# A change to a kernel

A Trainium2 kernel in Tile for eight cores. Each change is traced through the code before it is run; then its result is given, and at the end why.

## The inputs

From the reference program:

~~~python
kernel_name = 'mk_adaln_d1_jaxref_r4_396dff'
~~~

The reference program's inputs, by name, type and shape, before any split over the cores:

~~~text
L0_attn_x: bfloat16 [4, 1024, 256]
L0_attn_Wq: bfloat16 [256, 256]
L0_attn_bq: bfloat16 [256]
L0_attn_Wk: bfloat16 [256, 256]
L0_attn_bk: bfloat16 [256]
L0_attn_Wv: bfloat16 [256, 256]
L0_attn_bv: bfloat16 [256]
L0_attn_Wo: bfloat16 [256, 256]
L0_attn_bo: bfloat16 [256]
L0_ffn_wf: bfloat16 [256, 256]
L0_ffn_uf: bfloat16 [256, 256]
L0_ffn_bf: bfloat16 [256]
L0_ffn_wi: bfloat16 [256, 256]
L0_ffn_ui: bfloat16 [256, 256]
L0_ffn_bi: bfloat16 [256]
L0_ffn_wc: bfloat16 [256, 256]
L0_ffn_uc: bfloat16 [256, 256]
L0_ffn_bc: bfloat16 [256]
L0_ffn_wo: bfloat16 [256, 256]
L0_ffn_uo: bfloat16 [256, 256]
L0_ffn_bo: bfloat16 [256]
L0_ffn_in_c: bfloat16 [256]
L0_c: bfloat16 [4, 256]
L0_wmod: bfloat16 [256, 1536]
~~~

## The kernel

This version passes the check below.

~~~python
from concourse import mybir
import concourse.bass as bass
from concourse.masks import make_identity
F32 = mybir.dt.float32
BF = mybir.dt.bfloat16
ACT = mybir.ActivationFunctionType
ALU = mybir.AluOpType
AX = mybir.AxisListType
ET = mybir.EngineType
GROUPS = [list(range(8))]
EPS = 1e-5
SHIFT = 1.7 / 12.8
R_MIN, R_MAX = 1e-30, 1e28
ENGS = {ET.PE, ET.Activation, ET.DVE, ET.SP, ET.Pool}
def input_shard_spec():
    ab = ("core_a", "core_b")
    return {
        "L0_attn_x": (ab, None, None),
        "L0_c": (ab, None),
        "L0_attn_Wq": ("hbm", None),
        "L0_attn_Wk": ("hbm", None),
        "L0_attn_Wv": ("hbm", None),
        "L0_attn_bq": ("hbm",),
        "L0_attn_bv": ("hbm",),
    }
def flat(ap):
    n = len(ap.shape)
    names = " ".join("abcdef"[: n - 1])
    return ap.rearrange(f"p {names} -> p ({names})")
def kernel(tc, ins, outs):
    nc = tc.nc
    with (
        tc.sbuf_pool(name="const", bufs=1) as cp,
        tc.sbuf_pool(name="stage", bufs=2) as stp,
        tc.sbuf_pool(name="probs", bufs=4) as pp,
        tc.sbuf_pool(name="ph2", bufs=2) as p2,
        tc.psum_pool(name="psS", bufs=2) as psS,
        tc.psum_pool(name="psA", bufs=2) as psA,
        tc.psum_pool(name="psW", bufs=2) as psW,
    ):
        with tc.manual_schedule(engines=ENGS):
            miss, repeat = body(tc, nc, ins, outs[0], cp, stp, pp, p2, psS, psA, psW)
        redo = nc.values_load(miss[0:1, 0:1], min_val=0, max_val=1)
        with tc.If(redo > 0):
            repeat()
def body(tc, nc, ins, out, cp, stp, pp, p2, psS, psA, psW):
    x_d = ins["L0_attn_x"]
    row = lambda nm: ins[nm].rearrange("(o f) -> o f", o=1)
    xt = cp.tile([128, 8, 256], BF, name="xt")
    c_row = cp.tile([1, 256], BF, name="c_row")
    wmod = cp.tile([128, 2, 1536], BF, name="wmod")
    wmod_d = ins["L0_wmod"].rearrange("(k p) f -> p k f", p=128)
    wraw = {nm: cp.tile([128, 256], BF, name=f"{nm}_raw") for nm in ("Wk", "Wq", "Wv")}
    bq_row = cp.tile([1, 2, 4, 32], BF, name="bq_row")
    bvp = cp.tile([128, 128], BF, name="bvp")
    nc.vector.memset(bq_row[:], 0.0)
    def load_x(t, n):
        nc.sync.dma_start(out=xt[:, t : t + n, :], in_=x_d[0, 128 * t : 128 * (t + n), :].rearrange("(t p) f -> p t f", p=128))
    load_x(0, 2)
    nc.scalar.dma_start(out=c_row[:], in_=ins["L0_c"][:, :])
    load_x(2, 2)
    nc.scalar.dma_start(out=wmod[:, :, 0:512], in_=wmod_d[:, :, 0:512])
    nc.sync.dma_start(out=wraw["Wk"][:], in_=ins["L0_attn_Wk"][:, :])
    nc.sync.dma_start(out=wraw["Wq"][:], in_=ins["L0_attn_Wq"][:, :])
    nc.sync.dma_start(out=wraw["Wv"][:], in_=ins["L0_attn_Wv"][:, :])
    nc.sync.dma_start(
        out=bq_row[:, :, :, 0:16],
        in_=ins["L0_attn_bq"].rearrange("(o g j i) -> o g j i", o=1, g=2, j=4),
    )
    load_x(4, 4)
    nc.sync.dma_start(out=bvp[:], in_=row("L0_attn_bv").broadcast_to([128, 128]))
    xs2 = cp.tile([64, 2, 8, 256], BF, name="xs2")
    nc.sync.dma_start(out=xs2[:], in_=x_d[0, :, :].rearrange("(i s p) f -> p i s f", i=2, s=8))
    nc.sync.dma_start(out=wmod[:, :, 512:1536], in_=wmod_d[:, :, 512:1536])
    wo_a = cp.tile([128, 2, 256], BF, name="wo_a")
    nc.sync.dma_start(out=wo_a[:], in_=ins["L0_attn_Wo"].rearrange("(c p) f -> p c f", p=128))
    boB = cp.tile([4, 256], BF, name="boB")
    nc.sync.dma_start(out=boB[:], in_=row("L0_attn_bo").broadcast_to([4, 256]))
    wf_raw = {}
    for nm in ("wi", "wc", "wf", "wo", "ui", "uc", "uf", "uo"):
        w = cp.tile([128, 2, 256], BF, name=f"{nm}_raw")
        nc.sync.dma_start(out=w[:], in_=ins["L0_ffn_" + nm].rearrange("(c p) f -> p c f", p=128))
        wf_raw[nm] = w
    frow = cp.tile([128, 4, 256], BF, name="frow")
    inc_row = cp.tile([1, 256], BF, name="inc_row")
    ident = cp.tile([128, 128], BF, name="ident")
    make_identity(nc, ident[:])
    mhalf = cp.tile([128, 8], F32, name="mhalf")
    nc.gpsimd.memset(mhalf[:], -0.5)
    ones = cp.tile([128, 128], BF, name="ones")
    nc.vector.memset(ones[:], 1.0)
    wz = cp.tile([128, 512], BF, name="wz")
    nc.vector.memset(wz[:], 0.0)
    selmask = cp.tile([128, 128], BF, name="selmask")
    nc.vector.memset(selmask[:], 0.0)
    kmask = cp.tile([128, 2], F32, name="kmask")
    nc.vector.memset(kmask[:], 0.0)
    for j in range(4):
        nc.vector.memset(selmask[32 * j : 32 * j + 16, 32 * j + 16 : 32 * j + 17], -SHIFT)
        nc.vector.memset(kmask[32 * j : 32 * j + 32, j % 2 : j % 2 + 1], 1.0)
    wT = {nm: cp.tile([128, 2, 2, 4, 32], BF, name=f"{nm}T") for nm in ("Wk", "Wq")}
    nc.vector.memset(wT["Wk"][:], 0.0)
    nc.vector.memset(wT["Wq"][:], 0.0)
    attZ = [cp.tile([128, 1088], BF, name=f"attZ{i}") for i in range(2)]
    for a in attZ:
        nc.vector.memset(a[:], 0.0)
    nc.vector.memset(frow[:], 0.0)
    gpad = cp.tile([128, 2, 256], BF, name="gpad")
    boga = cp.tile([128, 256], BF, name="boga")
    nc.vector.memset(gpad[:], 0.0)
    nc.vector.memset(boga[:], 0.0)
    th = cp.tile([1, 256], F32, name="th")
    nc.scalar.activation(th[:], c_row[:], ACT.Tanh, scale=0.5)
    sil = cp.tile([1, 256], BF, name="sil")
    hc = cp.tile([1, 256], F32, name="hc")
    nc.scalar.activation(hc[:], c_row[:], ACT.Copy, scale=0.5)
    nc.vector.scalar_tensor_tensor(sil[:], th[:], 1.0, hc[:], op0=ALU.add, op1=ALU.mult)
    krow = cp.tile([128, 1], F32, name="krow")
    xn = cp.tile([128, 8, 256], BF, name="xn")
    hT = [cp.tile([128, 1024], BF, name=f"hT{d}") for d in range(2)]
    st = cp.tile([128, 8, 6], F32, name="st")
    mv = cp.tile([128, 8, 2], F32, name="mv")
    rs = cp.tile([128, 8], F32, name="rs")
    modA = cp.tile([128, 4], F32, name="modA")
    def ln_stats(p):
        for t in (2 * p, 2 * p + 1):
            nc.vector.bn_stats(st[:, t, :], xt[:, t, :])
        for t in (2 * p, 2 * p + 1):
            nc.vector.bn_aggr(mv[:, t, :], st[:, t, :])
        r = rs[:, 2 * p : 2 * p + 2]
        nc.vector.tensor_scalar(r, mv[:, 2 * p : 2 * p + 2, 1], EPS, None, op0=ALU.add)
        nc.gpsimd.tensor_tensor(r, r, mhalf[:, 0:2], op=ALU.pow)
    def ln_apply(p, eng=nc.vector):
        for t in (2 * p, 2 * p + 1):
            eng.tensor_scalar(xn[:, t, :], xt[:, t, :], mv[:, t, 0:1], rs[:, t : t + 1], op0=ALU.subtract, op1=ALU.mult)
    def h_transpose(p, pool, tag, act=False):
        if act:
            pts = [pool.tile([128, 2, 128], BF, name=tag)[:] for _ in range(2)]
        else:
            one = pool.tile([128, 2, 2, 128], BF, name=tag)
            pts = [one[:, 0], one[:, 1]]
        for d in range(2):
            for t in range(2):
                nc.tensor.transpose(pts[d][:, t, :], xn[:, 2 * p + t, 128 * d : 128 * d + 128], ident[:])
        for d in range(2):
            pt = pts[d]
            dst = hT[d][:, 256 * p : 256 * p + 256]
            if act and d == 0:
                nc.scalar.activation(dst, flat(pt), ACT.Identity, scale=modA[:, 2 + d : 3 + d], bias=modA[:, d : d + 1])
            else:
                nc.vector.tensor_scalar(dst, flat(pt), modA[:, 2 + d : 3 + d], modA[:, d : d + 1], op0=ALU.mult, op1=ALU.add)
    def warm(n):
        ps = psS.tile([128, 2, 512], F32, name="S")
        for _ in range(n):
            nc.tensor.matmul(ps[:, 0, :], lhsT=ones[:], rhs=wz[:], start=True, stop=True)
    warm(7)
    ps = psA.tile([128, 512], F32, name="acc")
    for k in range(2):
        nc.tensor.matmul(ps[:, k : k + 1], lhsT=sil[0:1, 128 * k : 128 * k + 128], rhs=ones[0:1, 0:1], start=True, stop=True)
    scT = cp.tile([128, 2], BF, name="scT")
    nc.scalar.activation(scT[:], ps[:, 0:2], ACT.Copy)
    warm(2)
    ln_stats(0)
    ln_stats(1)
    nc.vector.reduce_sum(krow[:], ident[:, 16:128:32], axis=AX.X)
    ln_apply(0)
    ln_apply(1)
    ps = psA.tile([128, 512], F32, name="acc")
    for m in range(4):
        for k in range(2):
            nc.tensor.matmul(ps[:, m : m + 1], lhsT=wmod[:, k, 128 * m : 128 * m + 128], rhs=scT[:, k : k + 1], start=(k == 0), stop=(k == 1))
    nc.scalar.activation(modA[:, 0:2], ps[:, 0:2], ACT.Copy)
    nc.scalar.activation(modA[:, 2:4], ps[:, 2:4], ACT.Copy, bias=1.0)
    awk = cp.tile([128, 2, 2, 4, 32], BF, name="awk")
    def turn_w(nm):
        pt = psW.tile([128, 2, 128], BF, name="w")
        for d in range(2):
            nc.tensor.transpose(pt[:, d, :], wraw[nm][:, 128 * d : 128 * d + 128], ident[:])
        src = pt[:].rearrange("p d (g j i) -> p g d j i", g=2, j=4)
        for d in range(2):
            nc.scalar.activation(wT[nm][:, :, d, :, 0:16], src[:, :, d], ACT.Copy)
    turn_w("Wk")
    nc.scalar.activation(awk[:], wT["Wk"][:], ACT.Abs)
    warm(2)
    h_transpose(0, psA, "acc", act=True)
    turn_w("Wq")
    wvT = cp.tile([128, 2, 128], BF, name="wvT")
    pt = psS.tile([128, 2, 128], BF, name="S")
    for d in range(2):
        nc.tensor.transpose(pt[:, d, :], wraw["Wv"][:, 128 * d : 128 * d + 128], ident[:])
    nc.vector.tensor_copy(wvT[:], pt[:])
    warm(1)
    h_transpose(1, psA, "acc", act=True)
    ps = psW.tile([128, 512], F32, name="w")
    for g in range(2):
        nc.tensor.matmul(ps[:, 2 + g : 3 + g], lhsT=bq_row[0:1, g].rearrange("o j i -> o (j i)"), rhs=ones[0:1, 0:1], start=True, stop=True)
    for g in range(2):
        for d in range(2):
            nc.tensor.matmul(ps[:, g : g + 1], lhsT=awk[:, g, d].rearrange("p j i -> p (j i)"), rhs=ones[:, 0:1], start=(d == 0), stop=(d == 1))
    kb = cp.tile([128, 4], F32, name="kb")
    nc.vector.tensor_copy(kb[:], ps[:, 0:4])
    bqc = kb[:, 2:4]
    bq4 = cp.tile([128, 2], F32, name="bq4")
    nc.vector.tensor_scalar(bq4[:], bqc, 0.25, None, op0=ALU.mult)
    sel = cp.tile([128, 2, 128], BF, name="sel")
    for g in range(2):
        nc.vector.tensor_scalar(sel[:, g, :], selmask[:], kb[:, g : g + 1], None, op0=ALU.mult)
    kX = [cp.tile([128, 1024], BF, name=f"kX{g}") for g in range(2)]
    qX = [cp.tile([128, 1024], BF, name=f"qX{g}") for g in range(2)]
    kZ = [cp.tile([128, 1024], BF, name=f"kZ{pr}") for pr in range(4)]
    vaug = cp.tile([128, 8, 8, 17], BF, name="vaug")
    nc.gpsimd.memset(vaug[:, :, :, 16:17], 1.0)
    rowmask = cp.tile([128, 1], F32, name="rowmask")
    def wcol(nm, g, d):
        return wT[nm][:, g, d].rearrange("p j i -> p (j i)")
    def k_proj(g, lh, pool, tag):
        pk = pool.tile([128, 512], F32, name=tag)
        for d in range(2):
            nc.tensor.matmul(pk[:], lhsT=wcol("Wk", g, d), rhs=hT[d][:, 512 * lh : 512 * lh + 512], start=(d == 0), stop=(d == 1))
        return pk
    def k_evac(g, lh, pk):
        nc.vector.tensor_scalar(kX[g][:, 512 * lh : 512 * lh + 512], pk[:], krow[:], None, op0=ALU.add)
    def k_mask(pr, lh, eng=nc.vector):
        sl = slice(512 * lh, 512 * lh + 512)
        eng.tensor_scalar(kZ[pr][:, sl], kX[pr // 2][:, sl], kmask[:, pr % 2 : pr % 2 + 1], None, op0=ALU.mult)
    def q_proj(g, qb, pool, tag, act=False):
        pq = pool.tile([128, 512], F32, name=tag)
        sl = slice(512 * qb, 512 * qb + 512)
        for d in range(2):
            nc.tensor.matmul(pq[:], lhsT=wcol("Wq", g, d), rhs=hT[d][:, sl], start=(d == 0), stop=(d == 1))
        yield 1
        aq = stp.tile([128, 512], BF, name="aq")
        if act:
            nc.scalar.activation(aq[:], pq[:], ACT.Abs, bias=bqc[:, g : g + 1])
        else:
            ab = stp.tile([128, 512], BF, name="aqb")
            nc.vector.tensor_scalar(ab[:], pq[:], bqc[:, g : g + 1], None, op0=ALU.add)
            nc.vector.scalar_tensor_tensor(aq[:], ab[:], -1.0, ab[:], op0=ALU.mult, op1=ALU.max)
        yield 1
        nc.tensor.matmul(pq[:], lhsT=sel[:, g, :], rhs=aq[:], start=False, stop=True, skip_group_check=True)
        if act and g == 0:
            nc.scalar.activation(qX[g][:, sl], pq[:], ACT.Identity, scale=0.25, bias=bq4[:, g : g + 1])
        else:
            nc.vector.tensor_scalar(qX[g][:, sl], pq[:], bqc[:, g : g + 1], 0.25, op0=ALU.add, op1=ALU.mult)
        yield 1
    def v_proj(half, pool, tag):
        pv = pool.tile([128, 4, 128], F32, name=tag)
        for t in range(4):
            kt = 4 * half + t
            for d in range(2):
                nc.tensor.matmul(pv[:, t, :], lhsT=hT[d][:, 128 * kt : 128 * kt + 128], rhs=wvT[:, d, :], start=(d == 0), stop=(d == 1))
        nc.vector.tensor_tensor(
            vaug[:, 4 * half : 4 * half + 4, :, 0:16],
            pv[:].rearrange("p t (h i) -> p t h i", i=16),
            bvp[:].rearrange("p (h i) -> p h i", i=16).unsqueeze(1).broadcast_to([128, 4, 8, 16]), op=ALU.add,
        )
        if half == 0:
            nc.vector.tensor_scalar(vaug[0:1, 0, :, 0:16], vaug[0:1, 0, :, 0:16], 0.5, None, op0=ALU.mult)
    qg = [q_proj(0, 0, psW, "w", act=True), q_proj(1, 0, psW, "w", act=True)]
    next(qg[0])
    pk = k_proj(0, 0, psA, "acc")
    next(qg[0])
    ln_stats(2)
    k_evac(0, 0, pk)
    k_mask(0, 0)
    next(qg[1])
    next(qg[0])
    v_proj(0, psA, "acc")
    next(qg[1])
    ln_apply(2)
    rall = cp.tile([128, 2, 4, 2, 4], F32, name="rall")
    St, Pt = {}, {}
    atn = {}
    accs = {}
    def emit_S(units, u):
        if u >= len(units):
            return
        qb, pr, kt = units[u]
        S = St[u] = psS.tile([128, 2, 512], F32, name="S")
        for hh in range(2):
            sl = slice(64 * hh, 64 * hh + 64)
            nc.tensor.matmul(S[:, hh, :], lhsT=kZ[pr][sl, 128 * kt : 128 * kt + 128], rhs=qX[pr // 2][sl, 512 * qb : 512 * qb + 512], start=True, stop=True)
    def emit_exp(u):
        P = Pt[u] = pp.tile([128, 2, 512], BF, name="P")
        nc.scalar.activation(P[:], St.pop(u)[:], ACT.Exp)
    def opens(units, u, trio):
        qb, pr, kt = units[u]
        return kt == 0 and not (trio and qb == 0 and pr in (1, 2))
    def last(qb, pr):
        return qb == 1 and pr == 3
    def emit_AV(units, u, trio):
        qb, pr, kt = units[u]
        P = Pt.pop(u)
        shared = trio and qb == 0 and pr < 3
        new = opens(units, u, trio)
        if new:
            accs[0 if shared else pr] = [psA.tile([128, 3, 2, 4, 17], F32, name="acc") for _ in range(1 if last(qb, pr) else 2)]
        acc = [a[:, pr if shared else 0] for a in accs[0 if shared else pr]]
        split = 1 if last(qb, pr) else 2
        for hh in range(2):
            h = 4 * (pr // 2) + pr % 2 + 2 * hh
            for qt in range(4):
                for kh in range(split):
                    sl = slice(128 // split * kh, 128 // split * (kh + 1))
                    nc.tensor.matmul(
                        acc[kh][:, hh, qt, :], lhsT=P[sl, hh, 128 * qt : 128 * qt + 128], rhs=vaug[sl, kt, h, :],
                        start=(new and hh == 0 and qt == 0), stop=(kt == 7 and hh == 1 and qt == 3), skip_group_check=True,
                    )
        if kt == 7:
            if pr == 0:
                atn[qb] = p2.tile([128, 4, 128], BF, name="atn")
            if split == 1:
                part = acc[0]
            else:
                both = stp.tile([128, 2, 4, 17], F32, name="part")
                nc.vector.tensor_copy(both[:], acc[1])
                nc.vector.tensor_tensor(both[:], both[:], acc[0], op=ALU.add)
                part = both[:]
            r = rall[:, qb, pr]
            nc.vector.reciprocal(r, part[:, :, :, 16])
            h = 4 * (pr // 2) + pr % 2
            nc.vector.tensor_tensor(
                atn[qb][:].rearrange("p t (h i) -> p h t i", i=16)[:, h : h + 3 : 2], part[:, :, :, 0:16],
                r.unsqueeze(3).broadcast_to([128, 2, 4, 16]), op=ALU.mult,
            )
    def send_att(qb):
        pt = psW.tile([128, 4, 128], BF, name="w")
        for qt in range(4):
            nc.tensor.transpose(pt[:, qt, :], atn[qb][:, qt, :], ident[:])
        attT = p2.tile([128, 512], BF, name="attT")
        nc.vector.tensor_copy(attT[:], flat(pt[:]))
        dst = attZ[qb][:, 64:1088].rearrange("p (r c) -> p r c", c=128)[:, :, 0:64]
        with tc.collective(replica_groups=GROUPS, shared_outs=[dst], sems=1) as cc:
            (sem,) = cc.sems
            inc = cc.remote_dma_broadcast_einops(
                dst, attT[:].rearrange("p (s l) -> p s l", s=8), remote_sem=sem, rearrange="R p S f -> S p R f",
            )
            cc.wait_inc(sem, inc, acquire=[dst])
    scs = cp.tile([128, 8, 2], BF, name="scs")
    scall = cp.tile([128, 8, 2], BF, name="scall")
    nc.gpsimd.tensor_copy(scs[:], scT[:].unsqueeze(1).broadcast_to([128, 8, 2]))
    xr = cp.tile([64, 2, 8, 256], BF, name="xr")
    xrow = cp.tile([128, 2, 2, 256], BF, name="xrow")
    with tc.collective(replica_groups=GROUPS, shared_outs=[xr[:], scall[:]], sems=1) as cc:
        (sem,) = cc.sems
        inc = cc.remote_dma_broadcast_einops(scall[:], scs[:], remote_sem=sem, rearrange="R p S f -> S p R f")
        for i in range(2):
            inc += cc.remote_dma_broadcast_einops(xr[:, i], xs2[:, i], remote_sem=sem, rearrange="R p S f -> S p R f")
        cc.wait_inc(sem, inc, acquire=[xr[:], scall[:]])
    for n, nm in enumerate(("bf", "bi", "bc", "bo")):
        nc.sync.dma_start(out=frow[0:1, n, :], in_=row("L0_ffn_" + nm))
    nc.sync.dma_start(out=inc_row[:], in_=row("L0_ffn_in_c"))
    xr_v = xr[:].rearrange("p i (b bb h) f -> bb h p i b f", b=2, bb=2)
    for bb in range(2):
        for i in range(2):
            nc.sync.dma_start(out=xrow[64 * bb : 64 * bb + 64, i], in_=xr_v[bb, 0][:, i])
    W2, ph = {}, {}
    def projections_rest():
        next(qg[1])
        k_mask(1, 0)
        yield 1
        ln_stats(3)
        yield 1
        p = k_proj(1, 0, psW, "w")
        k_evac(1, 0, p)
        k_mask(2, 0)
        yield 1
        h_transpose(2, psW, "w")
        ln_apply(3)
        yield 1
        yield 1
        h_transpose(3, psW, "w")
        yield 1
        yield 1
        p = k_proj(0, 1, psW, "w")
        k_evac(0, 1, p)
        k_mask(0, 1)
        yield 1
        k_mask(1, 1)
        v_proj(1, psW, "w")
        yield 1
        p = k_proj(1, 1, psW, "w")
        k_evac(1, 1, p)
        k_mask(2, 1)
        yield 1
        k_mask(3, 0)
        k_mask(3, 1)
        yield 1
    def q_rest():
        qs = [q_proj(g, 1, psW, "w") for g in range(2)]
        for order in ((0,), (0, 1), (1,), (), (0,), (1,)):
            for g in order:
                next(qs[g])
                yield 1
    def prep():
        scale = {"wi": 0.5, "wf": 0.5, "ui": 0.25, "uf": 0.25, "uc": 0.5, "uo": 0.5}
        sc4 = scall[:, 0::2, :]
        def turn(nm):
            raw = wo_a if nm == "Wo" else wf_raw[nm]
            pt = psW.tile([128, 2, 2, 128], BF, name="w")
            for i in range(2):
                for o in range(2):
                    nc.tensor.transpose(pt[:, i, o, :], raw[:, o, 128 * i : 128 * i + 128], ident[:])
            w = W2[nm] = cp.tile([128, 2, 256], BF, name=f"{nm}_T")
            nc.vector.tensor_scalar(flat(w[:]), flat(pt[:]), scale.get(nm, 1.0), None, op0=ALU.mult)
            if nm[0] == "u":
                h = W2[nm + "h"] = cp.tile([128, 2, 256], BF, name=f"{nm}_H")
                nc.gpsimd.tensor_scalar(flat(h[:]), flat(w[:]), 0.5, None, op0=ALU.mult)
        def ga_rows(n):
            ps = psW.tile([128, 2, 256], F32, name="w")
            for m in range(2):
                b = 2 * n + m
                nc.tensor.matmul(ps[:, m, :], lhsT=ident[:, b : b + 1].broadcast_to([128, 128]), rhs=gpad[:, 0, :], start=True, stop=True)
            gaB = stp.tile([128, 2, 256], BF, name="gaB")
            nc.vector.tensor_copy(gaB[:], ps[:])
            for m in range(2):
                nc.gpsimd.tensor_tensor(wob[:, 2 * n + m], W2["Wo"][:], gaB[:, m : m + 1, :].broadcast_to([128, 2, 256]), op=ALU.mult)
        turn("Wo")
        yield 1
        ps = psW.tile([4, 2, 256], F32, name="w")
        for n, col in enumerate((512, 1280)):
            for k in range(2):
                nc.tensor.matmul(ps[:, n, :], lhsT=sc4[:, :, k], rhs=wmod[:, k, col : col + 256], start=(k == 0), stop=(k == 1))
        yield 1
        sg = cp.tile([4, 2, 256], F32, name="sg")
        nc.vector.tensor_scalar(sg[:], ps[:], 0.0, -0.5, op0=ALU.is_ge, op1=ALU.add)
        ab = cp.tile([4, 2, 256], F32, name="ab")
        nc.vector.scalar_tensor_tensor(ab[:], sg[:], 4.0, ps[:], op0=ALU.mult, op1=ALU.mult)
        yield 1
        turn("wf")
        nc.vector.scalar_tensor_tensor(gpad[0:4], ab[:], 0.5, sg[:], op0=ALU.max, op1=ALU.mult)
        yield 1
        turn("wi")
        nc.vector.tensor_tensor(boga[0:4], boB[0:4], gpad[0:4, 0, :], op=ALU.mult)
        selb = W2["selb"] = cp.tile([128, 4, 64], BF, name="selb")
        nc.vector.tensor_copy(selb[:], ident[:, 0:4].unsqueeze(2).broadcast_to([128, 4, 64]))
        yield 1
        wob = W2["wob"] = cp.tile([128, 4, 2, 256], BF, name="wob")
        ga_rows(0)
        yield 1
        turn("wc")
        yield 1
        ga_rows(1)
        yield 1
        turn("wo")
        yield 1
        gbB = W2["gbB"] = cp.tile([128, 2, 256], BF, name="gbB")
        ps = psW.tile([128, 2, 256], F32, name="w")
        for b2 in range(2):
            nc.tensor.matmul(ps[:, b2, :], lhsT=selb[:, 2 * b2 : 2 * b2 + 2, :].rearrange("p b l -> p (b l)"), rhs=gpad[:, 1, :], start=True, stop=True)
        nc.vector.tensor_copy(gbB[:], ps[:])
        yield 1
        for nm in ("uf", "ui", "uc", "uo"):
            turn(nm)
            yield 1
        ps = psW.tile([128, 512], F32, name="w")
        for k in range(2):
            nc.tensor.matmul(ps[:, k : k + 1], lhsT=inc_row[0:1, 128 * k : 128 * k + 128], rhs=ones[0:1, 0:1], start=True, stop=True)
        for m in range(4):
            for k in range(2):
                nc.tensor.matmul(ps[:, 8 + 4 * m : 12 + 4 * m], lhsT=wmod[:, k, 768 + 128 * m : 896 + 128 * m], rhs=sc4[:, :, k], start=(k == 0), stop=(k == 1))
        e0 = W2["e0"] = cp.tile([128, 2, 64], BF, name="e0")
        nc.vector.tensor_scalar(e0[:], ps[:, 0:2].unsqueeze(2).broadcast_to([128, 2, 64]), 2.0, None, op0=ALU.mult)
        modB = W2["modB"] = cp.tile([128, 4, 4], F32, name="modB")
        nc.vector.tensor_copy(flat(modB[:])[:, 0:8], ps[:, 8:16])
        nc.vector.tensor_scalar(flat(modB[:])[:, 8:16], ps[:, 16:24], 1.0, None, op0=ALU.add)
        brow = W2["brow"] = cp.tile([128, 3, 256], BF, name="brow")
        nc.vector.tensor_scalar(brow[:, 0:2, :], frow[:, 0:2, :], 0.5, None, op0=ALU.mult)
        nc.vector.tensor_copy(brow[:, 2, :], frow[:, 2, :])
        brow0 = W2["brow0"] = cp.tile([128, 3, 256], BF, name="brow0")
        nc.vector.tensor_copy(brow0[:], brow[:])
        yield 1
        yield 1
        for lo, nms in ((0, ("uf", "ui")), (2, ("uc",))):
            ps = psW.tile([1, 2, 256], F32, name="w")
            for n, nm in enumerate(nms):
                for i in range(2):
                    nc.tensor.matmul(ps[:, n, :], lhsT=e0[:, i, 0:1], rhs=W2[nm][:, i, :], start=(i == 0), stop=(i == 1))
            nn = len(nms)
            nc.vector.tensor_tensor(brow0[0:1, lo : lo + nn, :], ps[:, 0:nn, :], brow[0:1, lo : lo + nn, :], op=ALU.add)
            yield 1
    def bank(kind):
        if kind == "S":
            return psS.tile([128, 2, 512], F32, name="S")[:, 0, :]
        if kind == "A":
            return psA.tile([128, 512], F32, name="acc")[:]
        return psW.tile([128, 512], F32, name="w")[:]
    def rows_in(piece, kind, act=False, slow=False):
        az = attZ[piece]
        st = p2.tile([128, 2, 6], F32, name="st2")
        mv = p2.tile([128, 2, 2], F32, name="mv2")
        rs = [p2.tile([128, 1], F32, name=f"rs2{b2}") for b2 in range(2)]
        x1 = p2.tile([128, 2, 256], F32, name="x1")
        x1n = [p2.tile([128, 256], BF, name=f"x1n{b2}") for b2 in range(2)]
        h2 = [p2.tile([128, 2, 128], BF, name=f"h2{b2}") for b2 in range(2)]
        ph[piece] = (h2, x1)
        ps = [bank(kind)[:, 0:256] for _ in range(2)]
        def own(b2):
            nc.tensor.matmul(ps[b2], lhsT=ident[:], rhs=xrow[:, piece, b2, :], start=True, stop=False, skip_group_check=True)
            nc.tensor.matmul(ps[b2], lhsT=W2["selb"][:, 2 * b2 : 2 * b2 + 2, :].rearrange("p b l -> p (b l)"), rhs=boga[:], start=False, stop=False, skip_group_check=True)
        def attended(b2):
            for bb in range(2):
                for hf in range(2):
                    R = 4 * b2 + 2 * bb + hf
                    o = 128 * R if bb else 128 * R + 64
                    nc.tensor.matmul(ps[b2], lhsT=az[:, o : o + 128], rhs=W2["wob"][:, 2 * b2 + bb, hf, :], start=False, stop=(bb == 1 and hf == 1), skip_group_check=True)
        def stats(b2):
            nc.vector.bn_stats(st[:, b2, :], ps[b2])
            nc.vector.bn_aggr(mv[:, b2, :], st[:, b2, :])
            nc.vector.tensor_scalar(rs[b2][:], mv[:, b2, 1:2], EPS, None, op0=ALU.add)
            nc.gpsimd.tensor_tensor(rs[b2][:], rs[b2][:], mhalf[:, 0:1], op=ALU.pow)
        def normal(b2):
            nc.vector.tensor_scalar(x1n[b2][:], ps[b2], mv[:, b2, 0:1], rs[b2][:], op0=ALU.subtract, op1=ALU.mult)
            if act:
                nc.scalar.activation(x1[:, b2, :], ps[b2], ACT.Copy)
            else:
                nc.vector.tensor_copy(x1[:, b2, :], ps[b2])
        def turn(b2):
            pt = psW.tile([128, 2, 128], BF, name="w")
            for i in range(2):
                nc.tensor.transpose(pt[:, i, :], x1n[b2][:, 128 * i : 128 * i + 128], ident[:])
            return pt
        def modulate(b2, pt):
            for bb in range(2):
                b = 2 * b2 + bb
                for i in range(2):
                    sl = slice(64 * bb, 64 * bb + 64)
                    nc.vector.tensor_scalar(
                        h2[b2][:, i, sl], pt[:, i, sl], W2["modB"][:, 2 + i, b : b + 1], W2["modB"][:, i, b : b + 1],
                        op0=ALU.mult, op1=ALU.add,
                    )
        if slow:
            own(0)
            yield 1
            own(1)
            yield 1
            attended(0)
            stats(0)
            yield 1
            attended(1)
            yield 1
            normal(0)
            yield 1
            yield 1
            modulate(0, turn(0))
            stats(1)
            yield 1
            yield 1
            normal(1)
            yield 1
            yield 1
            modulate(1, turn(1))
            yield 1
        else:
            own(0)
            own(1)
            yield 1
            attended(0)
            attended(1)
            stats(0)
            stats(1)
            yield 1
            normal(0)
            yield 1
            pt = turn(0)
            normal(1)
            modulate(0, pt)
            yield 1
            modulate(1, turn(1))
            yield 1
    def cell(piece, kind, split=False, flags=False, queue=None, slow=False):
        h2, x1 = ph[piece]
        gates = ("f", "i", "c")
        Gs = {}
        def g_bias(b):
            G = Gs[b] = bank(kind)[:, 0:384].rearrange("p (n o l) -> p n o l", n=3, o=2)
            br = W2["brow" if b else "brow0"]
            for n in range(3):
                for o in range(2):
                    nc.tensor.matmul(G[:, n, o, :], lhsT=br[:, n, 128 * o : 128 * o + 128], rhs=ones[:, 0:64], start=(n == 0 and o == 0), stop=False, skip_group_check=True)
        def g_x(b):
            for i in range(2):
                for n, nm in enumerate(gates):
                    for o in range(2):
                        nc.tensor.matmul(
                            Gs[b][:, n, o, :], lhsT=W2["w" + nm][:, i, 128 * o : 128 * o + 128], rhs=h2[b // 2][:, i, 64 * (b % 2) : 64 * (b % 2) + 64],
                            start=False, stop=(b == 0 and i == 1), skip_group_check=True,
                        )
        def g_u(G, half, u):
            for n, nm in enumerate(gates):
                for o in range(2):
                    for i in range(2):
                        nc.tensor.matmul(
                            G[:, n, o, :], lhsT=W2["u" + nm + half][:, i, 128 * o : 128 * o + 128], rhs=u[:, i, :],
                            start=False, stop=(half == "" and i == 1), skip_group_check=True,
                        )
        g_bias(0)
        yield 1
        g_x(0)
        yield 1
        if slow:
            yield 1
        e = W2["e0"]
        for b in range(4):
            G = Gs[b]
            if b:
                if split:
                    g_u(G, "h", u2)
                    g_u(G, "", u1)
                else:
                    g_u(G, "", e)
                yield 1
                if slow:
                    yield 1
            T = p2.tile([128, 3, 2, 64], F32, name="T")
            nc.scalar.activation(T[:, 0], G[:, 0], ACT.Tanh)
            nc.scalar.activation(T[:, 1:3], G[:, 1:3], ACT.Tanh)
            if b < 3:
                u1 = p2.tile([128, 2, 64], BF, name="u1")
                u2 = p2.tile([128, 2, 64], BF, name="u2")
                nc.vector.scalar_tensor_tensor(u2[:], T[:, 0], 1.0, e[:], op0=ALU.add, op1=ALU.mult)
                nc.vector.scalar_tensor_tensor(u1[:], T[:, 1], 1.0, T[:, 2], op0=ALU.add, op1=ALU.mult)
                e = p2.tile([128, 2, 64], F32 if split else BF, name=f"en{split}")
                nc.vector.scalar_tensor_tensor(e[:], u2[:], 0.5, u1[:], op0=ALU.mult, op1=ALU.add)
                if slow:
                    yield 1
                g_bias(b + 1)
                g_x(b + 1)
            else:
                H = bank(kind).rearrange("p (b f) -> p b f", b=2)
                nc.tensor.matmul(H, lhsT=ones[:], rhs=frow[:, 3:4, :].broadcast_to([128, 2, 256]), start=True, stop=False, skip_group_check=True)
                for b2 in range(2):
                    for i in range(2):
                        nc.tensor.matmul(H[:, b2, :], lhsT=h2[b2][:, i, :], rhs=W2["wo"][:, i, :], start=False, stop=False, skip_group_check=True)
                u1 = p2.tile([128, 2, 2, 64], BF, name="u1d")
                u2 = p2.tile([128, 2, 2, 64], BF, name="u2d")
                for bb in range(2):
                    nc.vector.scalar_tensor_tensor(u2[:, :, bb], T[:, 0], 1.0, e[:], op0=ALU.add, op1=ALU.mult)
                for bb in range(2):
                    nc.vector.scalar_tensor_tensor(u1[:, :, bb], T[:, 1], 1.0, T[:, 2], op0=ALU.add, op1=ALU.mult)
                while slow and not ended:
                    yield 1
            if b < 3 or not slow:
                yield 1
        for half, u in (("h", u2), ("", u1)):
            for i in range(2):
                nc.tensor.matmul(
                    H, lhsT=flat(u[:])[:, 128 * i : 128 * i + 128], rhs=W2["uo" + half][:, i : i + 1, :].broadcast_to([128, 2, 256]),
                    start=False, stop=(half == "" and i == 1), skip_group_check=True,
                )
        yield 2
        y = [p2.tile([128, 256], BF, name="y0"), p2.tile([128, 258], BF, name="y1")]
        ya = [p2.tile([128, 8, 256], BF, name="ya0"), p2.tile([128, 8, 258], BF, name="ya1")]
        tt = p2.tile([128, 2, 256], BF, name="tt")
        for b2 in range(2):
            nc.scalar.activation(tt[:, b2], H[:, b2, :], ACT.Tanh)
        yield 2
        if flags:
            nc.vector.tensor_copy(y[1][:, 256:258], W2["good"][:].broadcast_to([128, 2]))
        else:
            nc.vector.memset(y[1][:, 256:258], 0.0)
        for b2 in range(2):
            nc.vector.tensor_tensor(tt[:, b2], tt[:, b2], W2["gbB"][:, b2], op=ALU.mult)
            nc.vector.tensor_tensor(y[b2][:, 0:256], tt[:, b2], x1[:, b2], op=ALU.add)
        with tc.collective(replica_groups=GROUPS, shared_outs=[ya[0][:], ya[1][:]], sems=2) as cc:
            incs = [
                cc.remote_dma_broadcast_einops(ya[b2][:], y[b2][:], remote_sem=cc.sems[b2], repeat="R p f -> S p R f")
                for b2 in range(2)
            ]
            for b2 in range(2):
                cc.wait_inc(cc.sems[b2], incs[b2], acquire=[ya[b2][:]])
        yield 2
        od = out.rearrange("(b bb) (i r p) f -> i bb b p r f", bb=2, i=2, r=8)
        for b2 in range(2):
            for bb in range(2):
                q = nc.scalar if queue and bb else nc.sync
                q.dma_start(out=od[piece, bb, b2], in_=ya[b2][64 * bb : 64 * bb + 64, :, 0:256])
        W2["ya"] = ya[1]
        yield 2
    def count_good():
        lim = cp.tile([128, 4], F32, name="lim")
        good = cp.tile([128, 1], BF, name="good")
        rv = rall[:].rearrange("p a b c d -> p (a b c d)")
        nc.vector.tensor_reduce(lim[:, 0:1], rv, axis=AX.X, op=ALU.min)
        nc.vector.tensor_reduce(lim[:, 1:2], rv, axis=AX.X, op=ALU.max)
        nc.vector.tensor_scalar(lim[:, 2:3], lim[:, 0:1], R_MIN, None, op0=ALU.is_ge)
        nc.vector.tensor_scalar(lim[:, 3:4], lim[:, 1:2], R_MAX, None, op0=ALU.is_le)
        okb = cp.tile([128, 1], BF, name="okb")
        nc.vector.tensor_tensor(okb[:], lim[:, 2:3], lim[:, 3:4], op=ALU.mult)
        W2["okb"], W2["good"] = okb, good
    def sum_good():
        ps = psA.tile([128, 512], F32, name="acc")
        nc.tensor.matmul(ps[:, 0:1], lhsT=ones[:], rhs=W2["okb"][:], start=True, stop=True)
        nc.vector.tensor_copy(W2["good"][:], ps[:, 0:1])
    def side():
        yield from projections_rest()
        yield from q_rest()
        yield from prep()
        while not ready:
            yield 1
        yield 1
        yield 1
        send_att(0)
        for _ in range(4):
            yield 1
        yield from rows_in(0, "W", slow=True)
        yield from cell(0, "W", slow=True)
    def true_max_shift():
        nc.vector.tensor_scalar(rowmask[:], krow[:], -1.0, 1.0, op0=ALU.mult, op1=ALU.add)
        mx = cp.tile([128, 4, 128], BF, name="mx")
        m1 = cp.tile([128, 1], F32, name="m1")
        nc.vector.memset(mx[:], 0.0)
        for g in range(2):
            nc.vector.tensor_scalar(qX[g][:], qX[g][:], rowmask[:], None, op0=ALU.mult)
            for qb in range(2):
                for qt in range(4):
                    for j in range(4):
                        S = psS.tile([128, 2, 512], F32, name="S")
                        o = 512 * qb + 128 * qt
                        rows = slice(64 * (j // 2), 64 * (j // 2) + 64)
                        for kh in range(2):
                            nc.tensor.matmul(S[:, kh, :], lhsT=qX[g][rows, o : o + 128], rhs=kZ[2 * g + j % 2][rows, 512 * kh : 512 * kh + 512], start=True, stop=True)
                        nc.vector.tensor_reduce(m1[:], flat(S[:]), axis=AX.X, op=ALU.max)
                        nc.vector.tensor_scalar(mx[:, qt, 32 * j + 16 : 32 * j + 17], m1[:], -1.0, None, op0=ALU.mult)
                pt = psW.tile([128, 4, 128], BF, name="w")
                for qt in range(4):
                    nc.tensor.transpose(pt[:, qt, :], mx[:, qt, :], ident[:])
                sl = slice(512 * qb, 512 * qb + 512)
                nc.vector.tensor_tensor(qX[g][:, sl], qX[g][:, sl], flat(pt[:]), op=ALU.add)
    ready, ended = [], []
    halves = lambda qb: [(qb, pr, kt) for k0 in (0, 4) for pr in range(3) for kt in range(k0, k0 + 4)]
    whole = lambda qb, *prs: [(qb, pr, kt) for pr in prs for kt in range(8)]
    def attention(units, sg, trio=False):
        emit_S(units, 0)
        next(sg, None)
        emit_S(units, 1)
        behind = []
        for u in range(len(units)):
            emit_exp(u)
            emit_S(units, u + 2)
            behind.append(u)
            if not (u and opens(units, u, trio)):
                for v in behind:
                    emit_AV(units, v, trio)
                behind = []
            next(sg, None)
            if units[u] == (0, 3, 7):
                ready.append(1)
            if not trio and units[u] == (0, 3, 7):
                send_att(0)
        ended.append(1)
        send_att(1)
    first = side()
    attention(halves(0) + whole(0, 3) + whole(1, 0, 1, 2, 3), first, trio=True)
    rows = rows_in(1, "A", act=True)
    second = cell(1, "S", split=True, flags=True, queue=1)
    for turn in "00wr1wrrr1r10110d1s1":
        if turn == "r":
            next(rows)
        elif turn == "d":
            count_good()
        elif turn == "s":
            sum_good()
        elif turn == "w":
            warm(4)
        elif turn == "0":
            while next(first, 2) < 2:
                pass
        else:
            next(second)
    for _ in second:
        pass
    cnt = cp.tile([128, 1], F32, name="cnt")
    miss = cp.tile([128, 1], mybir.dt.int32, name="miss")
    nc.vector.tensor_reduce(cnt[:], W2["ya"][:, :, 256], axis=AX.X, op=ALU.min)
    nc.vector.tensor_scalar(miss[:], cnt[:], 127.5, None, op0=ALU.is_lt)
    def repeat():
        true_max_shift()
        attention(whole(0, 0, 1, 2, 3) + whole(1, 0, 1, 2, 3), iter(()))
        for piece in range(2):
            for _ in rows_in(piece, "A"):
                pass
            for _ in cell(piece, "S"):
                pass
    return miss, repeat
~~~

## The check

Each version is built for the chip and then run in the instruction-level simulator with its race detector on. The run must end, and the outputs must be finite and agree with the reference within bounds. A version can fail by a data race, a semaphore race, a deadlock, NaN or inf, wrong values, a read of memory that it has not written, or a refusal by the build. The simulator fills memory that was never written with NaN and refuses most reads of bytes that still belong to an earlier tile. Tile gives a tile its slot at its first write; tiles of one tag take their slots in the order in which the code first writes them, while other ready work may be reordered; a deadlock over slots is found when the kernel is built.

## Change 1, to the kernel above

~~~diff
--- before.py
+++ after.py
@@ -427,32 +427,20 @@
         ab = cp.tile([4, 2, 256], F32, name="ab")
         nc.vector.scalar_tensor_tensor(ab[:], sg[:], 4.0, ps[:], op0=ALU.mult, op1=ALU.mult)
         yield 1
+        nc.vector.scalar_tensor_tensor(gpad[0:4], ab[:], 0.5, sg[:], op0=ALU.max, op1=ALU.mult)
         turn("wf")
-        nc.vector.scalar_tensor_tensor(gpad[0:4], ab[:], 0.5, sg[:], op0=ALU.max, op1=ALU.mult)
-        yield 1
-        turn("wi")
+        yield 1
         nc.vector.tensor_tensor(boga[0:4], boB[0:4], gpad[0:4, 0, :], op=ALU.mult)
         selb = W2["selb"] = cp.tile([128, 4, 64], BF, name="selb")
         nc.vector.tensor_copy(selb[:], ident[:, 0:4].unsqueeze(2).broadcast_to([128, 4, 64]))
-        yield 1
         wob = W2["wob"] = cp.tile([128, 4, 2, 256], BF, name="wob")
+        yield 1
         ga_rows(0)
         yield 1
-        turn("wc")
+        turn("wi")
         yield 1
         ga_rows(1)
         yield 1
-        turn("wo")
-        yield 1
-        gbB = W2["gbB"] = cp.tile([128, 2, 256], BF, name="gbB")
-        ps = psW.tile([128, 2, 256], F32, name="w")
-        for b2 in range(2):
-            nc.tensor.matmul(ps[:, b2, :], lhsT=selb[:, 2 * b2 : 2 * b2 + 2, :].rearrange("p b l -> p (b l)"), rhs=gpad[:, 1, :], start=True, stop=True)
-        nc.vector.tensor_copy(gbB[:], ps[:])
-        yield 1
-        for nm in ("uf", "ui", "uc", "uo"):
-            turn(nm)
-            yield 1
         ps = psW.tile([128, 512], F32, name="w")
         for k in range(2):
             nc.tensor.matmul(ps[:, k : k + 1], lhsT=inc_row[0:1, 128 * k : 128 * k + 128], rhs=ones[0:1, 0:1], start=True, stop=True)
@@ -464,12 +452,21 @@
         modB = W2["modB"] = cp.tile([128, 4, 4], F32, name="modB")
         nc.vector.tensor_copy(flat(modB[:])[:, 0:8], ps[:, 8:16])
         nc.vector.tensor_scalar(flat(modB[:])[:, 8:16], ps[:, 16:24], 1.0, None, op0=ALU.add)
+        yield 1
+        turn("uf")
+        yield 1
+        turn("wc")
         brow = W2["brow"] = cp.tile([128, 3, 256], BF, name="brow")
         nc.vector.tensor_scalar(brow[:, 0:2, :], frow[:, 0:2, :], 0.5, None, op0=ALU.mult)
         nc.vector.tensor_copy(brow[:, 2, :], frow[:, 2, :])
+        yield 1
+        turn("ui")
         brow0 = W2["brow0"] = cp.tile([128, 3, 256], BF, name="brow0")
         nc.vector.tensor_copy(brow0[:], brow[:])
         yield 1
+        turn("uc")
+        yield 1
+        turn("wo")
         yield 1
         for lo, nms in ((0, ("uf", "ui")), (2, ("uc",))):
             ps = psW.tile([1, 2, 256], F32, name="w")
@@ -479,6 +476,14 @@
             nn = len(nms)
             nc.vector.tensor_tensor(brow0[0:1, lo : lo + nn, :], ps[:, 0:nn, :], brow[0:1, lo : lo + nn, :], op=ALU.add)
             yield 1
+        turn("uo")
+        yield 1
+        gbB = W2["gbB"] = cp.tile([128, 2, 256], BF, name="gbB")
+        ps = psW.tile([128, 2, 256], F32, name="w")
+        for b2 in range(2):
+            nc.tensor.matmul(ps[:, b2, :], lhsT=selb[:, 2 * b2 : 2 * b2 + 2, :].rearrange("p b l -> p (b l)"), rhs=gpad[:, 1, :], start=True, stop=True)
+        nc.vector.tensor_copy(gbB[:], ps[:])
+        yield 1
     def bank(kind):
         if kind == "S":
             return psS.tile([128, 2, 512], F32, name="S")[:, 0, :]
@@ -566,7 +571,9 @@
             normal(1)
             modulate(0, pt)
             yield 1
-            modulate(1, turn(1))
+            pt = turn(1)
+            yield 1
+            modulate(1, pt)
             yield 1
     def cell(piece, kind, split=False, flags=False, queue=None, slow=False):
         h2, x1 = ph[piece]
@@ -638,23 +645,20 @@
                     nc.vector.scalar_tensor_tensor(u2[:, :, bb], T[:, 0], 1.0, e[:], op0=ALU.add, op1=ALU.mult)
                 for bb in range(2):
                     nc.vector.scalar_tensor_tensor(u1[:, :, bb], T[:, 1], 1.0, T[:, 2], op0=ALU.add, op1=ALU.mult)
-                while slow and not ended:
-                    yield 1
-            if b < 3 or not slow:
-                yield 1
+            yield 1
         for half, u in (("h", u2), ("", u1)):
             for i in range(2):
                 nc.tensor.matmul(
                     H, lhsT=flat(u[:])[:, 128 * i : 128 * i + 128], rhs=W2["uo" + half][:, i : i + 1, :].broadcast_to([128, 2, 256]),
                     start=False, stop=(half == "" and i == 1), skip_group_check=True,
                 )
-        yield 2
+        yield 1
         y = [p2.tile([128, 256], BF, name="y0"), p2.tile([128, 258], BF, name="y1")]
         ya = [p2.tile([128, 8, 256], BF, name="ya0"), p2.tile([128, 8, 258], BF, name="ya1")]
         tt = p2.tile([128, 2, 256], BF, name="tt")
         for b2 in range(2):
             nc.scalar.activation(tt[:, b2], H[:, b2, :], ACT.Tanh)
-        yield 2
+        yield 1
         if flags:
             nc.vector.tensor_copy(y[1][:, 256:258], W2["good"][:].broadcast_to([128, 2]))
         else:
@@ -662,6 +666,8 @@
         for b2 in range(2):
             nc.vector.tensor_tensor(tt[:, b2], tt[:, b2], W2["gbB"][:, b2], op=ALU.mult)
             nc.vector.tensor_tensor(y[b2][:, 0:256], tt[:, b2], x1[:, b2], op=ALU.add)
+        while slow and not ended:
+            yield 1
         with tc.collective(replica_groups=GROUPS, shared_outs=[ya[0][:], ya[1][:]], sems=2) as cc:
             incs = [
                 cc.remote_dma_broadcast_einops(ya[b2][:], y[b2][:], remote_sem=cc.sems[b2], repeat="R p f -> S p R f")
@@ -689,20 +695,25 @@
         nc.vector.tensor_tensor(okb[:], lim[:, 2:3], lim[:, 3:4], op=ALU.mult)
         W2["okb"], W2["good"] = okb, good
     def sum_good():
-        ps = psA.tile([128, 512], F32, name="acc")
+        ps = psW.tile([128, 512], F32, name="w")
         nc.tensor.matmul(ps[:, 0:1], lhsT=ones[:], rhs=W2["okb"][:], start=True, stop=True)
         nc.vector.tensor_copy(W2["good"][:], ps[:, 0:1])
     def side():
-        yield from projections_rest()
-        yield from q_rest()
-        yield from prep()
-        while not ready:
-            yield 1
-        yield 1
-        yield 1
-        send_att(0)
-        for _ in range(4):
-            yield 1
+        since = 0
+        for steps in (projections_rest(), q_rest(), prep()):
+            for _ in steps:
+                yield 1
+                since += len(ready)
+                if since == 2:
+                    send_att(0)
+        while since < 2:
+            yield 1
+            since += len(ready)
+            if since == 2:
+                send_att(0)
+        while since < 7:
+            yield 1
+            since += 1
         yield from rows_in(0, "W", slow=True)
         yield from cell(0, "W", slow=True)
     def true_max_shift():
@@ -754,7 +765,7 @@
     attention(halves(0) + whole(0, 3) + whole(1, 0, 1, 2, 3), first, trio=True)
     rows = rows_in(1, "A", act=True)
     second = cell(1, "S", split=True, flags=True, queue=1)
-    for turn in "00wr1wrrr1r10110d1s1":
+    for turn in "0r1dwrwsrr1r1r0110111":
         if turn == "r":
             next(rows)
         elif turn == "d":
@@ -762,7 +773,7 @@
         elif turn == "s":
             sum_good()
         elif turn == "w":
-            warm(4)
+            warm(3)
         elif turn == "0":
             while next(first, 2) < 2:
                 pass
~~~

### Trace

1. The diff, in order.
- `prep`: reorders steps. `gpad` now comes before `turn("wf")`. The `wi`, `wc`, `wo` and `u*` turns, `e0`/`modB`, `brow`/`brow0` and `gbB` move. Tag "w" of psW (two slots) and cp tiles are touched; no shapes change.
- `rows_in`, fast branch: `turn(1)` and `modulate(1, pt)` are split by a yield, so a "w" tile is held across it.
- `cell`: the wait for `ended` moves from after `u1d`/`u2d` to before the y collective; two `yield 2` become `yield 1`.
- `sum_good`: bank moves from psA "acc" to psW "w".
- `side`: `send_att(0)` may now come inside the steps, counted by `since`.
- Turn string, and `warm(4)` to `warm(3)` on psS "S".

2. `prep`, names before reads. Is each `W2` entry set first? `ga_rows(0)` needs `wob`, `W2["Wo"]` and `gpad`: `turn("Wo")` is step 1, `gpad` step 4, `wob` step 5, `ga_rows(0)` step 6. `boga` reads `gpad` one step after its write. The `brow0` loop reads `e0` (step 9), `uf` (10), `ui` (12), `uc` (13) and `brow` (11), writes into `brow0` (12), and runs at 15 and 16. `gbB` reads `selb` (step 5) at step 18. All nine matrices, Wo, wf, wi, wc, wo, uf, ui, uc and uo, are still turned. Nothing is read unwritten.

3. `prep`, "w" slots. The tile `ps` of step 2 lives until `ab` in step 3 and no other "w" tile is created between. Every other step evacuates its own tile before its yield. At most one tile is held across a yield, so one of the two slots is free at each.

4. Where does `send_att(0)` fall? Calls of the side generator: one before the loop, then one per unit, so unit u is call u+2. `projections_rest` yields 11 times. `q_rest` yields 1+2+1+0+1+1 = 6, total 17. `prep` now yields 18 (Wo, ps, ab, wf, boga, ga0, wi, ga1, modB, uf, wc, ui, uc, wo, two brow0, uo, gbB), total 35. Unit (0,3,7) is index 31, call 33, and `ready` is appended after it. Call 34 gives `since` 1, call 35 gives 2, so `send_att(0)` is issued between the `uo` and `gbB` steps.

5. Is `atn[0]` complete then? Unit 31 has kt 7, so `opens` is false and its `emit_AV` runs in the same trip, before `ready.append(1)`. All four pr blocks are written. No "w" tile is held at that yield (step 3), so the transpose tile finds a slot.

6. Could it be sent twice, or never? `since` rises by one per resume, as `ready` has one entry in the trio pass. It equals 2 once; call 36 makes it 3 and the `while since < 2` loop is skipped. With `since < 7`, calls 37 to 40 raise it to 7 and `rows_in(0)` starts at call 40.

7. Side end of attention. `rows_in` slow yields at calls 40 to 50. `cell` yields g_bias 51, g_x 52, slow 53; b=0 54, 55; b=1 56 to 59; b=2 60 to 63; b=3 64, 65. There are 24+8+32 = 64 units, so the last call is 65. When `send_att(1)` comes, `Gs[3]` holds one "w" slot and `Gs[2]` was read by its tanh, so the transpose takes the other. A side lagging here would run the rest in the first "0".
In `rows_in` slow both "w" slots are held after `own(1)`; `turn(0)` follows `normal(0)`, the last read of `ps[0]`, so no cycle arises there.

8. First "0". `ended` is set, so the loop falls through. T, H, `tt` and y are issued, then the collective, and `yield 2`. H takes a "w" slot released by `Gs[3]` or by the copy into `attT`. Second "0": the output DMAs. Third "0": the remainder, then exhausted, and `next(first, 2)` gives 2. Zeros in the string: three, enough for `W2["ya"]` of piece 0 to be set before piece 1 overwrites it.

9. Rows and second. In `0r1dwrwsrr1r1r0110111`, r occurs six times and the fast branch yields six times (own, attended, normal, modulate 0, turn 1, modulate 1), so no StopIteration arises. `ph[1]` exists at the first 1. The eight 1s are: g_bias(0); g_x(0); b=0 with g_x(1); g_u; b=1 with g_x(2); g_u; b=2 with g_x(3); g_u. g_x(0) comes after the fourth r, where `modulate(0, pt)` wrote `h2[0]`. g_x(2) is the fifth 1, after the sixth r wrote `h2[1]`. The order holds.

10. `sum_good`. It runs at "s", after `count_good` at "d" and after two r's. Both psA slots then hold `ps[0]` and `ps[1]` of `rows_in`, unread by `normal`; an "acc" tile here would have waited on later reads. It is `psW.tile([128, 512], F32, name="w")`, and H was read by both `tt` activations in the first "0". One bank, one f32 column, `start=True`. The later `turn(0)` and `turn(1)` tiles find slots, since the copy into `good` releases this one. `rall` is complete for all pr by the end of `attention`. 128 ones sum to 128, exact in BF.

11. psS. `Gs[0]` holds one slot from the first 1. Each `warm(3)` takes the other, has no reader and finishes by itself. `Gs[1]` then takes that slot at the third 1, after the tanh reads of `Gs[0]`. No cycle.

12. The held `pt` of `turn(1)`. Between the fifth and sixth r only a "1" comes, which uses psS. The DVE read of `pt` follows the transposes by Tile's dependency.

13. Collectives. The order on every core stays att0, att1, y0, y1, because `while slow and not ended` still stands before the y collective. Could the earlier y0 wait block an engine that y0 needs? Which engine carries `cc.wait_inc` is not printed. Were it Pool, the `pow` of `rows_in(1)` would queue behind y0's arrival. Yet y0 depends only on `tt`, `gbB` and `x1` of piece 0, all issued earlier, so peers can always send. That is a delay and no cycle.

14. p2 tags T, tt, y0/y1, ya0/ya1 have two slots. Piece 0 has issued its last T and y accesses before piece 1 starts its cell, so T rotates less tangled than a mixed order would. In `repeat` the loops over `cell` ignore the yield values.

15. Weighing. No step found an unwritten read, a slot cycle or an uncounted yield. The riskiest new access is the `sum_good` tile in psW while psA is full, closed by `nc.scalar.activation(tt[:, b2], H[:, b2, :], ACT.Tanh)` having been issued in the first "0", which frees H. Next is the earlier `send_att(0)`, closed by the one-tile-per-yield count. The forecast is a pass, the remaining doubt lying in collective internals not printed.

Verdict before the run: it passes the check (chance of passing: 88 in 100).

### Result

The version passed the check.

## Why change 1 passed

A near version deadlocked:

~~~text
concourse.bass_interp.DeadlockException: Deadlock detected!
Tile acc_2213 (needed by I-2214, InstMatmult from kernel.py::699) is waiting for a slot of tag 'acc' (without tag= or offset=, a tile's tag is its name) of pool 'psA' (bufs=2); all of that tag's slots are held by acc_2168, acc_2169.
If the tiles on a line above must be live at the same time, raise bufs= for their tag or give some of them another tag.
Core 0, ins I-2215, InstTensorCopy from kernel.py::700 deadlocked waiting for instruction I-2214, InstMatmult from kernel.py::699 to complete in instruction I-2215
[cut]
~~~

From that version to this one:

~~~diff
--- before.py
+++ after.py
@@ -696,5 +696,5 @@
         W2["okb"], W2["good"] = okb, good
     def sum_good():
-        ps = psA.tile([128, 512], F32, name="acc")
+        ps = psW.tile([128, 512], F32, name="w")
         nc.tensor.matmul(ps[:, 0:1], lhsT=ones[:], rhs=W2["okb"][:], start=True, stop=True)
         nc.vector.tensor_copy(W2["good"][:], ps[:, 0:1])
~~~

The place most likely to break was `sum_good()`. In `"0r1dwrwsrr1r1r0110111"` the `s` comes after two `r`. By then `own` and `attended` have filled `ps[0]` and `ps[1]` through `bank("A")`. Their last reads, in `normal(0)` and `normal(1)`, come at the third and fourth `r`. psA has `bufs=2`, so tag "acc" has no free slot at `s`.

The line that keeps it right is `ps = psW.tile([128, 512], F32, name="w")`. Piece 0's last "w" tile, H, has its last readers, the two `tt` activations, issued in the first `0`, so a "w" slot comes free with nothing later needed.

The near version differed only in taking psA. Its message says acc_2213 waits for a slot of 'acc' held by acc_2168 and acc_2169 (likely `ps[0]` and `ps[1]`), and that I-2215, the copy into `good`, waits for matmul I-2214. The copy and the `x1n` read in `normal` both sit on the Vector engine (with `act=True` the `x1` read is on the Scalar engine), likely kept in code order by `manual_schedule`, so a read that each slot must see before it is freed stands behind the copy.

The deciding rule, stated in the message, is that a tile waits while all slots of its tag are held. The original kernel used psA here too, but its string `"00wr1wrrr1r10110d1s1"` puts `s` after all five `r`.

The trace in hindsight. The forecast was right. Step 10 decided it: it found both psA slots held with `normal` still to come, and closed the risk with the psW tile. The near run confirms the waiting it described and shows that it ends in deadlock.

Step 13 says "y0 depends only on `tt`, `gbB` and `x1` of piece 0"; `nc.vector.memset(y[1][:, 256:258], 0.0)` also writes part of what is sent, and it too is issued earlier. Step 13 also rested on a guess that the wait might sit on Pool. By default `cc.wait_inc` executes nothing and holds no engine, so the delay it feared does not arise.

Recounting gives 35 side yields before the filler, six `r`, eight `1` and three `0`, as traced. The build settles the doubt about slots, and the pass settles that about collectives for the simulator only; a chip was not run.

To carry over. When a change moves a helper that takes a PSUM tile between the fill and the last read of other tiles of that tag, count the tag's free slots there and check whether the reads that free one stand behind the helper's own work on the same engine.
